# Final output stage of the attention and mixture-of-experts block: how the double-buffered stores signal completion

A Trainium2 kernel in raw Bass, reviewed for correctness before it was run.

## The reference

~~~python
import numpy as np
import jax
import jax.numpy as jnp
def _softmax(x, axis=-1):
    return jax.nn.softmax(x, axis=axis)
def _gelu(x):
    return jax.nn.gelu(x, approximate=True)
def _silu(x):
    return jax.nn.silu(x)
def _sigmoid(x):
    return jax.nn.sigmoid(x)
def _layernorm(x, axis=-1, eps=1e-05):
    m = jnp.mean(x, axis=axis, keepdims=True)
    v = jnp.var(x, axis=axis, keepdims=True)
    return (x - m) / jnp.sqrt(v + eps)
def _scatter_add(tgt, idx, src, axis=0):
    return tgt.at[idx].add(src)
def _segment_sum(src, seg, n):
    return jax.ops.segment_sum(src, seg, n)
kernel_name = 'mk_recurrent_d1_jaxref_r8_49a0fe'
def setup_inputs(seed: int=0):
    np.random.seed(seed)
    _w = jnp.asarray
    def _L0_attn_setup():
        import jax, jax.numpy as jnp
        import numpy as np
        EMBED = 128
        HEADS = 16
        SPARSITY = 4
        B, S = (2, 256)
        def _mask(seq_len):
            i = jnp.arange(seq_len)[:, None]
            j = jnp.arange(seq_len)[None, :]
            upper = j > i
            return upper | upper & ((j - i) % SPARSITY != 0)
        key = jax.random.key(seed)
        k0, k1, k2, k3, k4 = jax.random.split(key, 5)
        E = EMBED
        x = jax.random.normal(k0, (B, S, E), jnp.float32)
        in_proj_w = jax.random.normal(k1, (3 * E, E), jnp.float32) * E ** (-0.5)
        in_proj_b = jax.random.normal(k2, (3 * E,), jnp.float32) * 0.02
        out_proj_w = jax.random.normal(k3, (E, E), jnp.float32) * E ** (-0.5)
        out_proj_b = jax.random.normal(k4, (E,), jnp.float32) * 0.02
        return {'x': x, 'in_proj_w': in_proj_w, 'in_proj_b': in_proj_b, 'out_proj_w': out_proj_w, 'out_proj_b': out_proj_b}
    _L0_attn_in = _L0_attn_setup()
    def _L0_ffn_setup():
        import jax, jax.numpy as jnp
        import numpy as np
        from jax import lax
        B, L, D, E, K, DFF = (4, 256, 128, 8, 2, 256)
        key = jax.random.key(seed)
        k1, k2, k3, k4, k5 = jax.random.split(key, 5)
        s = 0.02
        return {'x': jax.random.normal(k1, (B, L, D), dtype=jnp.float32), 'Wr': jax.random.normal(k2, (D, E), dtype=jnp.float32) * s, 'Wg': jax.random.normal(k3, (E, D, DFF), dtype=jnp.float32) * s, 'Wu': jax.random.normal(k4, (E, D, DFF), dtype=jnp.float32) * s, 'Wd': jax.random.normal(k5, (E, DFF, D), dtype=jnp.float32) * s}
    _L0_ffn_in = _L0_ffn_setup()
    _d = {'L0_attn_x': _L0_attn_in['x'], 'L0_attn_in_proj_w': _L0_attn_in['in_proj_w'], 'L0_attn_in_proj_b': _L0_attn_in['in_proj_b'], 'L0_attn_out_proj_w': _L0_attn_in['out_proj_w'], 'L0_attn_out_proj_b': _L0_attn_in['out_proj_b'], 'L0_ffn_Wr': _L0_ffn_in['Wr'], 'L0_ffn_Wg': _L0_ffn_in['Wg'], 'L0_ffn_Wu': _L0_ffn_in['Wu'], 'L0_ffn_Wd': _L0_ffn_in['Wd']}
    _x0 = _d['L0_attn_x']
    _d['L0_attn_x'] = jax.random.normal(jax.random.fold_in(jax.random.key(seed), 1), (2, 1024, 128), dtype=_x0.dtype)
    del _x0
    return _d
def reference(L0_attn_x, L0_attn_in_proj_w, L0_attn_in_proj_b, L0_attn_out_proj_w, L0_attn_out_proj_b, L0_ffn_Wr, L0_ffn_Wg, L0_ffn_Wu, L0_ffn_Wd):
    def _L0_attn_ref(x, in_proj_w, in_proj_b, out_proj_w, out_proj_b):
        import jax, jax.numpy as jnp
        import numpy as np
        EMBED = 128
        HEADS = 16
        SPARSITY = 4
        B, S = (2, 256)
        def _mask(seq_len):
            i = jnp.arange(seq_len)[:, None]
            j = jnp.arange(seq_len)[None, :]
            upper = j > i
            return upper | upper & ((j - i) % SPARSITY != 0)
        b, s, e = x.shape
        h = HEADS
        d = e // h
        qkv = x @ in_proj_w.T + in_proj_b
        q, k, v = jnp.split(qkv, 3, axis=-1)
        q = q.reshape(b, s, h, d)
        k = k.reshape(b, s, h, d)
        v = v.reshape(b, s, h, d)
        scores = jnp.einsum('bqhd,bkhd->bhqk', q, k) * d ** (-0.5)
        scores = jnp.where(_mask(s)[None, None], -jnp.inf, scores)
        attn = jax.nn.softmax(scores, axis=-1)
        ctx = jnp.einsum('bhqk,bkhd->bqhd', attn, v).reshape(b, s, e)
        return ctx @ out_proj_w.T + out_proj_b
    def _L0_ffn_ref(x, Wr, Wg, Wu, Wd):
        import jax, jax.numpy as jnp
        import numpy as np
        from jax import lax
        B, L, D, E, K, DFF = (4, 256, 128, 8, 2, 256)
        Bq, Lq, Dq = x.shape
        T = Bq * Lq
        xf = x.reshape(T, Dq)
        probs = jax.nn.softmax(xf @ Wr, axis=-1)
        k_vals, k_ids = lax.top_k(probs, K)
        k_w = k_vals / jnp.sum(k_vals, axis=-1, keepdims=True)
        combine = jnp.zeros((T, probs.shape[-1]), dtype=x.dtype)
        combine = combine.at[jnp.arange(T)[:, None], k_ids].add(k_w)
        def step(acc, params):
            wg, wu, wd, ce = params
            h = jax.nn.relu(xf @ wg) * (xf @ wu)
            return (acc + ce[:, None] * (h @ wd), None)
        acc0 = jnp.zeros((T, Dq), dtype=x.dtype)
        out, _ = lax.scan(step, acc0, (Wg, Wu, Wd, combine.T))
        return out.reshape(Bq, Lq, Dq)
    x = L0_attn_x
    xn = _layernorm(x, axis=-1)
    s = _L0_attn_ref(xn, L0_attn_in_proj_w, L0_attn_in_proj_b, L0_attn_out_proj_w, L0_attn_out_proj_b)
    g = _silu(_L0_ffn_ref(xn, L0_ffn_Wr, L0_ffn_Wg, L0_ffn_Wu, L0_ffn_Wd))
    x = x + s * g
    return x
_drawn_inputs = setup_inputs
def setup_inputs(seed=0):
    import zlib
    import numpy as np
    out = dict(_drawn_inputs(seed))
    spreads = {}
    factors = {'L0_attn_in_proj_w': 8.0,
     'L0_attn_in_proj_b': 8.0,
     'L0_attn_out_proj_w': 8.0,
     'L0_attn_out_proj_b': 182.482,
     'L0_ffn_Wr': 8.0,
     'L0_ffn_Wg': 8.0,
     'L0_ffn_Wu': 8.0,
     'L0_ffn_Wd': 8.0}
    for name, (base, spread) in spreads.items():
        noise = np.random.default_rng([zlib.crc32(name.encode()), seed]).standard_normal(out[name].shape)
        drawn = base * np.exp(spread * noise) if base else spread * noise
        out[name] = jnp.asarray(drawn.astype(out[name].dtype))
    for name, factor in factors.items():
        out[name] = (out[name] * factor).astype(out[name].dtype)
    return out
~~~

## The kernel before

This version failed with a semaphore race:

~~~text
SemaphoreRace: DVE (I-1077) waits for semaphore $160 stored >= 16, which can be met by SP (I-172) (incremented it to 16) and also by SP (I-174) (incremented it to 32): on hardware the wait may pass after either.
~~~

~~~python
from contextlib import ExitStack
import concourse.bass as bass
from concourse import mybir
F32 = mybir.dt.float32
BF16 = mybir.dt.bfloat16
ALU = mybir.AluOpType
ACT = mybir.ActivationFunctionType
X = mybir.AxisListType.X
P = 128
B, S, E = 2, 1024, 128
H, D = 16, 8
G = 4
PAIRS = G // 2
UNITS = B * H // G
TILES = B * S // P
QB = S // P
CH = 512
EXPERTS, DFF = 8, 256
FC = DFF // P
TOK = B * S // UNITS
Q_PARTS = (0, 0, 0, 1, 1, 2)
K_PARTS = (0, 1, 2, 0, 1, 0)
NT = len(Q_PARTS)
ROWS = NT * D
HALF = P // 2
SLOT = 32
SCALE = float(D) ** -0.5
EPS = 1e-5
MASKED = -1e30
A_TILES = [(qb, kc, pr) for qb in range(QB) for kc in range(qb * P // CH + 1) for pr in range(PAIRS)]
B_STEPS = [(qc, kb) for qc in range(S // CH) for kb in range((qc + 1) * CH // P)]
NA, NB = len(A_TILES), len(B_STEPS)
CHUNKS = S // CH
LAST_STEP = [max(i for i, (q, _) in enumerate(B_STEPS) if q == qc) for qc in range(CHUNKS)]
NC = EXPERTS * FC
A_SLOTS = 12
A_PER = NA // A_SLOTS
M_STEPS, SILU_STEPS, CTX_STEPS = 5, 3, 2
M_COLS = 2 * 3 * PAIRS * QB
def build(nc, x, w_in, b_in, b_in_row, w_out, b_out, w_router, w_gate, w_up, w_down, out):
    q_scr = nc.dram_tensor("q_scratch", (B, P, NT, S), BF16).ap()
    k_scr = nc.dram_tensor("k_scratch", (B, P, NT, S), BF16).ap()
    ce_scr = nc.dram_tensor("combine_scratch", (EXPERTS, B * S), F32).ap()
    ctx = ExitStack()
    with ctx:
        def sb(name, shape, dt=F32):
            return ctx.enter_context(nc.sbuf_tensor(name, shape, dt))
        def sem(name):
            return ctx.enter_context(nc.semaphore(name))
        ps = ctx.enter_context(nc.psum_tensor("ps", [P, 8, CH], F32))
        x_sb = sb("x_sb", [P, TILES, E])
        xn_t = sb("xn_t", [P, B * S])
        w_in_sb = sb("w_in_sb", [P, 3 * E])
        w_out_sb = sb("w_out_sb", [P, E])
        b_qk = sb("b_qk", [P, 2])
        b_v = sb("b_v", [P, E])
        b_o = sb("b_o", [P, 1])
        wr_sb = sb("wr_sb", [P, EXPERTS])
        wg_sb = sb("wg_sb", [P, EXPERTS, DFF])
        wu_sb = sb("wu_sb", [P, EXPERTS, DFF])
        wd_sb = sb("wd_sb", [P, EXPERTS * FC, E])
        ident = sb("ident", [P, P])
        ident_h = sb("ident_h", [P, P], BF16)
        mask_q = sb("mask_q", [P, P], BF16)
        mask_k = sb("mask_k", [P, P], BF16)
        rank = sb("rank", [P, EXPERTS])
        ones_rows = sb("ones_rows", [3, 2 * S], BF16)
        q_a = sb("q_a", [P, PAIRS, S], BF16)
        k_a = sb("k_a", [P, PAIRS, 2, S], BF16)
        q_b = sb("q_b", [P, PAIRS, S], BF16)
        k_b = sb("k_b", [P, PAIRS, 2, S], BF16)
        v_all = sb("v_all", [P, UNITS, QB, G, SLOT])
        v_b = sb("v_b", [P, QB, G, SLOT])
        ce_b = sb("ce_b", [P, EXPERTS, TOK])
        x_cur = sb("x_cur", [P, TOK])
        x_ce = sb("x_ce", [P, EXPERTS, TOK])
        gate = sb("gate", [P, 2, TOK])
        hid = sb("hid", [P, 2, TOK])
        probs = sb("probs", [P, 2, G, CH])
        mx = sb("mx", [P, CHUNKS, 2, PAIRS, QB])
        neg_m = sb("neg_m", [P, 2, PAIRS, QB])
        m_rest = sb("m_rest", [P, 2, 2, PAIRS, QB])
        m_parts = sb("m_parts", [P, 2, 3, PAIRS, QB], BF16)
        m_t = sb("m_t", [M_COLS, P], BF16)
        raw_t = sb("raw_t", [P, CH])
        rsum = sb("rsum", [P, 4, G])
        ctx_n = sb("ctx_n", [P, UNITS, QB, G * D])
        ctx_row = sb("ctx_row", [P, TILES, E])
        silu_b = sb("silu_b", [P, 3, TOK])
        g_t = sb("g_t", [P, B * S])
        parts = sb("parts", [P, 2, 3, S], BF16)
        rest = sb("rest", [P, 2, S])
        stat = sb("stat", [P, 8, TILES])
        rt = sb("rt", [P, 12, TILES, EXPERTS])
        rs = sb("rs", [P, 8, TILES])
        ce_t = sb("ce_t", [P, P])
        last = x_ce[:, :, :].rearrange("p (a b) t -> p a (b t)", a=4)
        ctx_t, y_t = last[:, 0:2, :], last[:, 2:4, :]
        o_sb = ce_b[:, 0:4, :].rearrange("p (a b) t -> p a (b t)", a=2)
        x_loaded = [sem(f"x_loaded{b}") for b in range(B)]
        proj_loaded = sem("proj_loaded")
        ffn_loaded = sem("ffn_loaded")
        consts_ready = sem("consts_ready")
        pool_step = sem("pool_step")
        ones_ready = sem("ones_ready")
        ones_placed = sem("ones_placed")
        centred = sem("centred")
        squared = sem("squared")
        var_ready = sem("var_ready")
        sd_ready = sem("sd_ready")
        dve_step = sem("dve_step")
        xn_ready = sem("xn_ready")
        xn_turned = sem("xn_turned")
        xnt_ready = sem("xnt_ready")
        qk_done = sem("qk_done")
        v_done = sem("v_done")
        high_ready = sem("high_ready")
        rest_ready = sem("rest_ready")
        mid_ready = sem("mid_ready")
        low_ready = sem("low_ready")
        v_ready = sem("v_ready")
        scr_written = sem("scr_written")
        logits_done = sem("logits_done")
        logits_cut = sem("logits_cut")
        router_exp = sem("router_exp")
        combine_ready = sem("combine_ready")
        combine_turned = sem("combine_turned")
        combine_copied = sem("combine_copied")
        combine_written = sem("combine_written")
        a_loaded = sem("a_loaded")
        b_loaded = sem("b_loaded")
        m_loaded = sem("m_loaded")
        ce_loaded = sem("ce_loaded")
        xcur_ready = sem("xcur_ready")
        a_scored = sem("a_scored")
        a_reduced = sem("a_reduced")
        m_step = sem("m_step")
        m_turned = sem("m_turned")
        m_copied = sem("m_copied")
        gu_done = sem("gu_done")
        relu_done = sem("relu_done")
        hid_ready = sem("hid_ready")
        ffn_done = sem("ffn_done")
        ez_done = sem("ez_done")
        silu_step = sem("silu_step")
        b_scored = sem("b_scored")
        exp_done = sem("exp_done")
        pv_done = sem("pv_done")
        raw_copied = sem("raw_copied")
        raw_turned = sem("raw_turned")
        ctx_step = sem("ctx_step")
        ctx_gathered = sem("ctx_gathered")
        ctx_turned = sem("ctx_turned")
        ctxt_ready = sem("ctxt_ready")
        proj_done = sem("proj_done")
        y_ready = sem("y_ready")
        y_turned = sem("y_turned")
        o_ready = sem("o_ready")
        stored = sem("stored")
        block = ctx.enter_context(nc.Block())
        def span_a(i):
            qb, kc, _ = A_TILES[i]
            w = min(CH, (qb + 1) * P - kc * CH)
            return w, kc == qb * P // CH
        def span_b(i):
            qc, kb = B_STEPS[i]
            q0 = max(qc * CH, kb * P)
            return q0, (qc + 1) * CH - q0, kb * P >= qc * CH
        @block.sync
        def _(sp):
            xv = x.rearrange("b (t p) e -> b p t e", p=P)
            for b in range(B):
                sp.dma_start(x_sb[:, b * QB:(b + 1) * QB, :], xv[b]).then_inc(x_loaded[b], 16)
            sp.dma_start(w_in_sb[:, :], w_in).then_inc(proj_loaded, 16)
            sp.dma_start(b_qk[:, :], b_in[:, 0:2]).then_inc(proj_loaded, 16)
            sp.dma_start(b_v[:, :], b_in_row[:, 2 * E:3 * E].to_broadcast([P, E])).then_inc(proj_loaded, 16)
            sp.dma_start(wr_sb[:, :], w_router).then_inc(proj_loaded, 16)
            sp.dma_start(wg_sb[:, :, :], w_gate.rearrange("e d f -> d e f")).then_inc(ffn_loaded, 16)
            sp.dma_start(wu_sb[:, :, :], w_up.rearrange("e d f -> d e f")).then_inc(ffn_loaded, 16)
            sp.dma_start(wd_sb[:, :, :], w_down.rearrange("e (c f) d -> f (e c) d", f=P)).then_inc(ffn_loaded, 16)
            sp.dma_start(w_out_sb[:, :], w_out).then_inc(ffn_loaded, 16)
            sp.dma_start(b_o[:, :], b_out).then_inc(ffn_loaded, 16)
            sp.wait_ge(ones_ready, 2)
            for hh in range(2):
                r = hh * HALF + ROWS
                sp.dma_start(k_b[r:r + 3, :, hh, :], ones_rows[:, :].rearrange("r (a s) -> r a s", a=2))\
                  .then_inc(ones_placed, 16)
            for b in range(B):
                for i, (scr, parts_of) in enumerate(((q_scr, Q_PARTS), (k_scr, K_PARTS))):
                    sp.wait_ge(high_ready, 2 * b + i + 1)
                    sp.wait_ge(mid_ready, 2 * b + i + 1)
                    sp.wait_ge(low_ready, 2 * b + i + 1)
                    for t, part in enumerate(parts_of):
                        sp.dma_start(scr[b, :, t, :], parts[:, i, part, :]).then_inc(scr_written, 16)
                sp.wait_ge(scr_written, 16 * 2 * NT * (b + 1))
            q_u = q_scr.rearrange("b (g a c d) t s -> (b g) c (d t) a s", g=H // G, a=PAIRS, c=2)
            k_u = k_scr.rearrange("b (g a c d) t s -> (b g) c (d t) a s", g=H // G, a=PAIRS, c=2)
            def load_qk(q_to, k_to, n, done):
                for hh in range(2):
                    r = slice(hh * HALF, hh * HALF + ROWS)
                    sp.dma_start(q_to[r, :, :], q_u[n, hh]).then_inc(done, 16)
                    sp.dma_start(k_to[r, :, hh, :], k_u[n, hh]).then_inc(done, 16)
            def load_ce(n):
                src = ce_scr[:, bass.ts(n, TOK)].unsqueeze(0).to_broadcast([P, EXPERTS, TOK])
                sp.dma_start(ce_b[:, :, :], src).then_inc(ce_loaded, 16)
            def load_b(n):
                load_qk(q_b, k_b, n, b_loaded)
                sp.dma_start(v_b[:, :, :, :].rearrange("p k g s -> p (k g s)"),
                             v_flat[:, bass.ts(n, QB * G * SLOT)]).then_inc(b_loaded, 16)
            def load_m(n):
                sp.wait_ge(m_copied, n + 1)
                for hh in range(2):
                    r = hh * HALF + ROWS
                    sp.dma_start(q_b[r:r + 3, :, :].rearrange("r a (b q) -> r a b q", q=P),
                                 m_t[hh * M_COLS // 2:(hh + 1) * M_COLS // 2, :]).then_inc(m_loaded, 16)
            v_flat = v_all[:, :, :, :, :].rearrange("p u k g s -> p (u k g s)")
            sp.wait_ge(consts_ready, 1)
            load_qk(q_a, k_a, 0, a_loaded)
            sp.wait_ge(v_ready, B * QB // 2)
            load_b(0)
            sp.wait_ge(combine_copied, 1)
            sp.dma_start(ce_scr.rearrange("e (t k) -> (e t) k", k=P), ce_t[:, :]).then_inc(combine_written, 16)
            sp.wait_ge(combine_written, 16)
            load_ce(0)
            load_m(0)
            with sp.Fori(1, UNITS) as n:
                sp.wait_ge(a_scored, n * NA)
                load_qk(q_a, k_a, n, a_loaded)
                sp.wait_ge(xcur_ready, n * (EXPERTS + 1))
                load_ce(n)
                sp.wait_ge(pv_done, n * NB)
                load_b(n)
                load_m(n)
            ov = out.rearrange("b (t p) e -> p (b t) e", p=P)
            for c in range(B * CHUNKS):
                sp.wait_ge(o_ready, c + 1)
                sp.dma_start(ov[:, 4 * c:4 * c + 4, :], o_sb[:, c % 2, :].rearrange("p (t e) -> p t e", e=E))\
                  .then_inc(stored, 16)
            sp.wait_ge(stored, 16 * B * CHUNKS)
        @block.gpsimd
        def _(pool):
            steps = [0]
            def link(ins):
                steps[0] += 1
                ins.then_inc(pool_step, 1)
                pool.wait_ge(pool_step, steps[0])
            nc.gpsimd.memset(ident[:, :], 0.0)
            nc.gpsimd.memset(ident_h[:, :], 0.0)
            nc.gpsimd.memset(mask_q[:, :], 0.0)
            nc.gpsimd.memset(mask_k[:, :], 0.0)
            nc.gpsimd.memset(ones_rows[:, :], 1.0).then_inc(ones_ready, 1)
            for e in range(EXPERTS):
                link(nc.gpsimd.memset(rank[:, e:e + 1], float(EXPERTS - e)))
            for m in (ident, ident_h):
                nc.gpsimd.affine_select(out=m[:, :], in_=m[:, :], compare_op=ALU.not_equal, fill=1.0, base=0,
                                        pattern=[[-1, P]], channel_multiplier=1)
            nc.gpsimd.affine_select(out=mask_q[:, :], in_=mask_q[:, :], compare_op=ALU.is_ge, fill=MASKED, base=0,
                                    pattern=[[-1, P]], channel_multiplier=1)
            link(nc.gpsimd.affine_select(out=mask_k[:, :], in_=mask_k[:, :], compare_op=ALU.is_ge, fill=MASKED,
                                         base=0, pattern=[[1, P]], channel_multiplier=-1))
            nc.gpsimd.memset(k_b[:, :, :, :].bitcast(F32), 0.0)
            nc.gpsimd.memset(q_b[:, :, :].bitcast(F32), 0.0).then_inc(ones_ready, 1)
            nc.gpsimd.memset(k_a[:, :, :, :].bitcast(F32), 0.0)
            nc.gpsimd.memset(q_a[:, :, :].bitcast(F32), 0.0).then_inc(consts_ready, 1)
            for b in range(B):
                for i in range(2):
                    pool.wait_ge(rest_ready, 2 * b + i + 1)
                    if b:
                        pool.wait_ge(scr_written, 16 * 2 * NT * b)
                    nc.gpsimd.tensor_copy(parts[:, i, 1, :], rest[:, i, :]).then_inc(mid_ready, 1)
                    pool.wait_ge(mid_ready, 2 * b + i + 1)
                    nc.gpsimd.tensor_tensor(parts[:, i, 2, :], rest[:, i, :], parts[:, i, 1, :], ALU.subtract)\
                      .then_inc(low_ready, 1)
            def inputs(n):
                tok = xn_t[:, bass.ts(n, TOK)]
                nc.gpsimd.tensor_copy(x_cur[:, :], tok).then_inc(xcur_ready, 1)
                for e in range(EXPERTS):
                    nc.gpsimd.tensor_tensor(x_ce[:, e, :], tok, ce_b[:, e, :], ALU.mult).then_inc(xcur_ready, 1)
            pool.wait_ge(xnt_ready, 1)
            pool.wait_ge(ce_loaded, 16)
            inputs(0)
            with pool.Fori(1, UNITS) as n:
                pool.wait_ge(gu_done, n * NC)
                pool.wait_ge(ce_loaded, n * 16 + 16)
                inputs(n)
            for c in range(B * CHUNKS):
                b, t0 = c // CHUNKS, (c % CHUNKS) * 4
                pool.wait_ge(ctx_step, (b * (H // G) * CHUNKS + (H // G - 1) * CHUNKS + c % CHUNKS + 1) * CTX_STEPS)
                nc.gpsimd.tensor_copy(
                    ctx_row[:, 4 * c:4 * c + 4, :].rearrange("p t (g e) -> p t g e", g=H // G),
                    ctx_n[:, b * (H // G):(b + 1) * (H // G), t0:t0 + 4, :].rearrange("p g t e -> p t g e"))\
                  .then_inc(ctx_gathered, 1)
        @block.scalar
        def _(act):
            sq = probs[:, :, :, :].rearrange("p a g c -> p (a g c)")
            for b in range(B):
                act.wait_ge(centred, b + 1)
                nc.scalar.activation(sq[:, 2048 + b * 1024:2048 + (b + 1) * 1024],
                                     sq[:, b * 1024:(b + 1) * 1024], ACT.Square).then_inc(squared, 1)
                act.wait_ge(var_ready, b + 1)
                nc.scalar.activation(stat[:, 2, b * QB:(b + 1) * QB], stat[:, 1, b * QB:(b + 1) * QB], ACT.Sqrt)\
                  .then_inc(sd_ready, 1)
            for b in range(B):
                act.wait_ge(xn_turned, b + 1)
                nc.scalar.activation(xn_t[:, b * S:(b + 1) * S], ps[:, 0:2, :].rearrange("p a c -> p (a c)"),
                                     ACT.Copy).then_inc(xnt_ready, 1)
                for i in range(2):
                    act.wait_ge(qk_done, 2 * b + i + 1)
                    if b:
                        act.wait_ge(scr_written, 16 * 2 * NT * b)
                    if b == 0 and i == 0:
                        act.wait_ge(proj_loaded, 64)
                    nc.scalar.activation(parts[:, i, 0, :],
                                         ps[:, 2 + 2 * i:4 + 2 * i, :].rearrange("p a c -> p (a c)"),
                                         ACT.Identity, bias=b_qk[:, i:i + 1]).then_inc(high_ready, 1)
            act.wait_ge(logits_cut, 1)
            nc.scalar.activation(rt[:, 1, :, :], rt[:, 0, :, :], ACT.Exp).then_inc(router_exp, 1)
            act.wait_ge(combine_turned, 1)
            nc.scalar.activation(ce_t[:, :], ps[:, 1, 0:P], ACT.Copy).then_inc(combine_copied, 1)
            def feed_forward(n):
                for s in range(NC):
                    act.wait_ge(gu_done, n * NC + s + 1)
                    nc.scalar.activation(gate[:, s % 2, :], ps[:, 4 + s % 2, 0:TOK], ACT.Relu)\
                      .then_inc(relu_done, 1)
                    if s == A_SLOTS + 1:
                        act.wait_ge(m_turned, n + 1)
                        nc.scalar.activation(m_t[:, :], ps[0:M_COLS, 6, 0:P // 2].bitcast(BF16), ACT.Copy)\
                          .then_inc(m_copied, 1)
                act.wait_ge(ffn_done, n + 1)
                nc.scalar.activation(silu_b[:, 0, :], ps[:, 7, 0:TOK], ACT.Exp, scale=-1.0).then_inc(ez_done, 1)
            def exps(n):
                for s in range(NB):
                    _, w, _ = span_b(s)
                    for pr in range(PAIRS):
                        i = s * PAIRS + pr
                        act.wait_ge(b_scored, n * NB * PAIRS + i + 1)
                        k = 2 * (i % 3)
                        nc.scalar.activation(probs[:, s % 2, 2 * pr:2 * pr + 2, 0:w], ps[:, k:k + 2, 0:w],
                                             ACT.Exp, scale=SCALE).then_inc(exp_done, 1)
            feed_forward(0)
            with act.Fori(1, UNITS) as n:
                exps(n - 1)
                feed_forward(n)
            exps(UNITS - 1)
            for c in range(B * CHUNKS):
                act.wait_ge(ctx_turned, c + 1)
                if c >= 2:
                    act.wait_ge(proj_done, c - 1)
                nc.scalar.activation(ctx_t[:, c % 2, :], ps[:, 4 * (c % 2), :], ACT.Copy).then_inc(ctxt_ready, 1)
        @block.vector
        def _(dve):
            steps = [0]
            def link(ins):
                steps[0] += 1
                ins.then_inc(dve_step, 1)
                dve.wait_ge(dve_step, steps[0])
            sq = probs[:, :, :, :].rearrange("p a g c -> p (a g c)")
            nc.vector.memset(mx[:, :, :, :, :], 4 * MASKED)
            link(nc.vector.memset(v_all[:, :, :, :, :], 0.0))
            link(nc.vector.memset(v_all[:, :, :, :, D:D + 1], 1.0))
            for b in range(B):
                t = slice(b * QB, (b + 1) * QB)
                xcb = sq[:, b * 1024:(b + 1) * 1024].rearrange("p (t e) -> p t e", e=E)
                xsq = sq[:, 2048 + b * 1024:2048 + (b + 1) * 1024].rearrange("p (t e) -> p t e", e=E)
                dve.wait_ge(x_loaded[b], 16)
                link(nc.vector.tensor_reduce(stat[:, 0, t], x_sb[:, t, :], X, ALU.add))
                link(nc.vector.tensor_scalar(stat[:, 0, t], stat[:, 0, t], 1.0 / E, None, ALU.mult))
                nc.vector.tensor_tensor(xcb, x_sb[:, t, :], stat[:, 0, t].unsqueeze(2).to_broadcast([P, QB, E]),
                                        ALU.subtract).then_inc(centred, 1)
                dve.wait_ge(squared, b + 1)
                link(nc.vector.tensor_reduce(stat[:, 1, t], xsq, X, ALU.add))
                nc.vector.tensor_scalar(stat[:, 1, t], stat[:, 1, t], 1.0 / E, EPS, ALU.mult, ALU.add)\
                  .then_inc(var_ready, 1)
                dve.wait_ge(sd_ready, b + 1)
                link(nc.vector.reciprocal(stat[:, 3, t], stat[:, 2, t]))
                link(nc.vector.tensor_tensor(stat[:, 4, t], stat[:, 3, t], stat[:, 3, t], ALU.mult))
                link(nc.vector.tensor_tensor(stat[:, 5, t], stat[:, 4, t], stat[:, 1, t], ALU.mult))
                link(nc.vector.tensor_scalar(stat[:, 6, t], stat[:, 5, t], -0.5, 1.5, ALU.mult, ALU.add))
                link(nc.vector.tensor_tensor(stat[:, 7, t], stat[:, 6, t], stat[:, 3, t], ALU.mult))
                nc.vector.tensor_tensor(xcb, xcb, stat[:, 7, t].unsqueeze(2).to_broadcast([P, QB, E]), ALU.mult)\
                  .then_inc(xn_ready, 1)
            for b in range(B):
                for i in range(2):
                    dve.wait_ge(high_ready, 2 * b + i + 1)
                    if b:
                        dve.wait_ge(low_ready, i + 1)
                    nc.vector.scalar_tensor_tensor(
                        out=rest[:, i, :], in0=ps[:, 2 + 2 * i:4 + 2 * i, :].rearrange("p a c -> p (a c)"),
                        scalar=b_qk[:, i:i + 1], in1=parts[:, i, 0, :], op0=ALU.add, op1=ALU.subtract)\
                      .then_inc(rest_ready, 1)
                dve.wait_ge(v_done, b + 1)
                for g in range(H // G):
                    nc.vector.tensor_tensor(
                        v_all[:, b * (H // G) + g, :, :, 0:D],
                        ps[:, 6:8, :].rearrange("p a (t h d) -> p (a t) h d", t=4, d=D)[:, :, g * G:(g + 1) * G, :],
                        b_v[:, g * G * D:(g + 1) * G * D].rearrange("p (h d) -> p h d", d=D).unsqueeze(1)
                        .to_broadcast([P, QB, G, D]), ALU.add).then_inc(v_ready, 1)
            def wide(a):
                return a.unsqueeze(2).to_broadcast([P, TILES, EXPERTS])
            rank_w = rank[:, :].unsqueeze(1).to_broadcast([P, TILES, EXPERTS])
            dve.wait_ge(consts_ready, 1)
            dve.wait_ge(logits_done, 1)
            lg = ps[:, 0, 0:TILES * EXPERTS].rearrange("p (t e) -> p t e", e=EXPERTS)
            link(nc.vector.tensor_reduce(rs[:, 0, :], lg, X, ALU.max))
            nc.vector.tensor_tensor(rt[:, 0, :, :], lg, wide(rs[:, 0, :]), ALU.subtract).then_inc(logits_cut, 1)
            dve.wait_ge(router_exp, 1)
            p = rt[:, 1, :, :]
            link(nc.vector.tensor_reduce(rs[:, 1, :], p, X, ALU.max))
            def first_of(v, top, eq, key, at, mask):
                link(nc.vector.tensor_tensor(rt[:, eq, :, :], v, wide(rs[:, top, :]), ALU.is_equal))
                link(nc.vector.tensor_tensor(rt[:, key, :, :], rt[:, eq, :, :], rank_w, ALU.mult))
                link(nc.vector.tensor_reduce(rs[:, at, :], rt[:, key, :, :], X, ALU.max))
                link(nc.vector.tensor_tensor(rt[:, mask, :, :], rt[:, key, :, :], wide(rs[:, at, :]), ALU.is_equal))
            first_of(p, 1, 2, 3, 2, 4)
            link(nc.vector.scalar_tensor_tensor(out=rt[:, 5, :, :], in0=rt[:, 4, :, :], scalar=-2.0, in1=p,
                                                op0=ALU.mult, op1=ALU.add))
            link(nc.vector.tensor_reduce(rs[:, 3, :], rt[:, 5, :, :], X, ALU.max))
            first_of(rt[:, 5, :, :], 3, 6, 7, 4, 8)
            link(nc.vector.tensor_tensor(rs[:, 5, :], rs[:, 1, :], rs[:, 3, :], ALU.add))
            link(nc.vector.reciprocal(rs[:, 6, :], rs[:, 5, :]))
            link(nc.vector.tensor_tensor(rt[:, 9, :, :], rt[:, 4, :, :], rt[:, 8, :, :], ALU.add))
            link(nc.vector.tensor_tensor(rt[:, 10, :, :], rt[:, 9, :, :], p, ALU.mult))
            nc.vector.tensor_tensor(rt[:, 11, :, :].rearrange("p t e -> p (t e)").rearrange("p (e t) -> p t e", t=TILES),
                                    rt[:, 10, :, :], wide(rs[:, 6, :]), ALU.mult).then_inc(combine_ready, 1)
            def ctx_norm(n, qc):
                at = n * CHUNKS + qc
                dve.wait_ge(raw_turned, at + 1)
                raw = ps[:, 7, :].rearrange("p (t g s) -> p t g s", t=4, s=SLOT)
                nc.vector.reciprocal(rsum[:, :, :], raw[:, :, :, D]).then_inc(ctx_step, 1)
                dve.wait_ge(ctx_step, at * CTX_STEPS + 1)
                nc.vector.tensor_tensor(
                    ctx_f[:, bass.ts(n, QB * G * D)].rearrange("p (t g d) -> p t g d", g=G, d=D)[:, 4 * qc:4 * qc + 4],
                    raw[:, :, :, 0:D], rsum[:, :, :].unsqueeze(3).to_broadcast([P, 4, G, D]), ALU.mult)\
                  .then_inc(ctx_step, 1)
            ctx_f = ctx_n[:, :, :, :].rearrange("p u t e -> p (u t e)")
            def raw_copy(n, qc):
                dve.wait_ge(pv_done, n * NB + LAST_STEP[qc] + 1)
                nc.vector.tensor_copy(raw_t[:, :], ps[:, 6, :]).then_inc(raw_copied, 1)
            def reduce_tile(n, i):
                qb, kc, pr = A_TILES[i]
                w, _ = span_a(i)
                k = 2 * (i % 2)
                dve.wait_ge(a_scored, n * NA + i + 1)
                nc.vector.tensor_reduce(mx[:, kc, :, pr, qb], ps[:, k:k + 2, 0:w], X, ALU.max).then_inc(a_reduced, 1)
            def hidden(n, s):
                dve.wait_ge(relu_done, n * NC + s + 1)
                nc.vector.tensor_tensor(hid[:, s % 2, :], gate[:, s % 2, :], ps[:, 4 + s % 2, TOK:2 * TOK], ALU.mult)\
                  .then_inc(hid_ready, 1)
            def split_max(n):
                dve.wait_ge(a_reduced, (n + 1) * NA)
                at = n * M_STEPS
                nc.vector.tensor_tensor(neg_m[:, :, :, :], mx[:, 0], mx[:, 1], ALU.max).then_inc(m_step, 1)
                dve.wait_ge(m_step, at + 1)
                nc.vector.tensor_scalar(m_parts[:, :, 0], neg_m[:, :, :, :], -1.0, None, ALU.mult).then_inc(m_step, 1)
                dve.wait_ge(m_step, at + 2)
                nc.vector.scalar_tensor_tensor(out=m_rest[:, 0], in0=neg_m[:, :, :, :], scalar=-1.0,
                                               in1=m_parts[:, :, 0], op0=ALU.mult, op1=ALU.subtract)\
                  .then_inc(m_step, 1)
                dve.wait_ge(m_step, at + 3)
                nc.vector.tensor_copy(m_parts[:, :, 1], m_rest[:, 0]).then_inc(m_step, 1)
                dve.wait_ge(m_step, at + 4)
                nc.vector.tensor_tensor(m_parts[:, :, 2], m_rest[:, 0], m_parts[:, :, 1], ALU.subtract)\
                  .then_inc(m_step, 1)
            def silu(n):
                dve.wait_ge(ez_done, n + 1)
                at = n * SILU_STEPS
                nc.vector.tensor_scalar(silu_b[:, 1, :], silu_b[:, 0, :], 1.0, None, ALU.add).then_inc(silu_step, 1)
                dve.wait_ge(silu_step, at + 1)
                nc.vector.reciprocal(silu_b[:, 2, :], silu_b[:, 1, :]).then_inc(silu_step, 1)
                dve.wait_ge(silu_step, at + 2)
                nc.vector.tensor_tensor(g_t[:, bass.ts(n, TOK)], ps[:, 7, 0:TOK], silu_b[:, 2, :], ALU.mult)\
                  .then_inc(silu_step, 1)
            def phase_a(n, before):
                for s in range(NC):
                    if s < A_SLOTS:
                        for i in range(A_PER):
                            reduce_tile(n, s * A_PER + i)
                            if i == 0:
                                hidden(n, s)
                    else:
                        hidden(n, s)
                    if s == 0 and before is not None:
                        ctx_norm(before, CHUNKS - 1)
                    if s == A_SLOTS - 1:
                        split_max(n)
                silu(n)
            def phase_b(n):
                for qc in range(CHUNKS):
                    raw_copy(n, qc)
                    if qc < CHUNKS - 1:
                        ctx_norm(n, qc)
            phase_a(0, None)
            with dve.Fori(1, UNITS) as n:
                phase_b(n - 1)
                phase_a(n, n - 1)
            phase_b(UNITS - 1)
            ctx_norm(UNITS - 1, CHUNKS - 1)
            for c in range(B * CHUNKS):
                k = 4 * (c % 2)
                dve.wait_ge(proj_done, c + 1)
                if c >= 2:
                    dve.wait_ge(y_turned, c - 1)
                nc.vector.scalar_tensor_tensor(out=y_t[:, c % 2, :], in0=ps[:, k + 1, :], scalar=b_o[:, 0:1],
                                               in1=g_t[:, c * CH:(c + 1) * CH], op0=ALU.add, op1=ALU.mult)\
                  .then_inc(y_ready, 1)
                dve.wait_ge(y_turned, c + 1)
                if c >= 2:
                    dve.wait_ge(stored, 16 * (c - 1))
                nc.vector.tensor_tensor(o_sb[:, c % 2, :], ps[:, k + 2, :],
                                        x_sb[:, 4 * c:4 * c + 4, :].rearrange("p t e -> p (t e)"), ALU.add)\
                  .then_inc(o_ready, 1)
        @block.tensor
        def _(pe):
            sq = probs[:, :, :, :].rearrange("p a g c -> p (a g c)")
            pe.wait_ge(pool_step, EXPERTS + 1)
            for b in range(B):
                pe.wait_ge(xn_ready, b + 1)
                if b:
                    pe.wait_ge(xnt_ready, b)
                for t in range(QB):
                    mm = nc.tensor.transpose(ps[:, t // 4, (t % 4) * P:(t % 4 + 1) * P],
                                             sq[:, b * 1024 + t * E:b * 1024 + (t + 1) * E], ident[:, :])
                mm.then_inc(xn_turned, 1)
                pe.wait_ge(xnt_ready, b + 1)
                if b == 0:
                    pe.wait_ge(proj_loaded, 64)
                for i in range(2):
                    if b:
                        pe.wait_ge(rest_ready, 2 * b - 1 + i)
                    for c in range(CHUNKS):
                        mm = nc.tensor.matmul(ps[:, 2 + 2 * i + c, :], w_in_sb[:, i * E:(i + 1) * E],
                                              xn_t[:, b * S + c * CH:b * S + (c + 1) * CH], start=True, stop=True)
                    mm.then_inc(qk_done, 1)
                if b:
                    pe.wait_ge(v_ready, b * H // G)
                for t in range(QB):
                    mm = nc.tensor.matmul(ps[:, 6 + t // 4, (t % 4) * P:(t % 4 + 1) * P],
                                          xn_t[:, b * S + t * P:b * S + (t + 1) * P], w_in_sb[:, 2 * E:3 * E],
                                          start=True, stop=True)
                mm.then_inc(v_done, 1)
            for t in range(TILES):
                mm = nc.tensor.matmul(ps[:, 0, t * EXPERTS:(t + 1) * EXPERTS], xn_t[:, t * P:(t + 1) * P],
                                      wr_sb[:, :], start=True, stop=True)
            mm.then_inc(logits_done, 1)
            pe.wait_ge(combine_ready, 1)
            nc.tensor.transpose(ps[:, 1, 0:P], rt[:, 11, :, :].rearrange("p t e -> p (t e)"), ident[:, :])\
              .then_inc(combine_turned, 1)
            pe.wait_ge(rest_ready, 2 * B)
            pe.wait_ge(v_ready, B * H // G)
            pe.wait_ge(ffn_loaded, 80)
            pe.wait_ge(combine_copied, 1)
            def gate_up(n, s):
                e, c = s // FC, s % FC
                if c == 0:
                    pe.wait_ge(xcur_ready, n * (EXPERTS + 1) + e + 2)
                f = slice(c * P, (c + 1) * P)
                nc.tensor.matmul(ps[:, 4 + s % 2, 0:TOK], wg_sb[:, e, f], x_cur[:, :], start=True, stop=True)
                nc.tensor.matmul(ps[:, 4 + s % 2, TOK:2 * TOK], wu_sb[:, e, f], x_ce[:, e, :], start=True, stop=True)\
                  .then_inc(gu_done, 1)
            def down(n, s):
                pe.wait_ge(hid_ready, n * NC + s + 1)
                mm = nc.tensor.matmul(ps[:, 7, 0:TOK], wd_sb[:, s, :], hid[:, s % 2, :],
                                      start=(s == 0), stop=(s == NC - 1))
                if s == NC - 1:
                    mm.then_inc(ffn_done, 1)
            def score_a(n, i):
                qb, kc, pr = A_TILES[i]
                w, diagonal = span_a(i)
                if i >= 2:
                    pe.wait_ge(a_reduced, n * NA + i - 1)
                for hh in range(2):
                    bank = 2 * (i % 2) + hh
                    mm = nc.tensor.matmul(ps[:, bank, 0:w], q_a[:, pr, qb * P:(qb + 1) * P],
                                          k_a[:, pr, hh, kc * CH:kc * CH + w], start=True, stop=not diagonal)
                    if diagonal:
                        mm = nc.tensor.matmul(ps[:, bank, w - P:w], ident_h[:, :], mask_q[:, :],
                                              start=False, stop=True)
                mm.then_inc(a_scored, 1)
            def turn_raw(n, qc):
                pe.wait_ge(raw_copied, n * CHUNKS + qc + 1)
                for t in range(4):
                    mm = nc.tensor.transpose(ps[:, 7, t * P:(t + 1) * P], raw_t[:, t * P:(t + 1) * P], ident[:, :])
                mm.then_inc(raw_turned, 1)
            def phase_a(n, before):
                pe.wait_ge(a_loaded, n * 64 + 64)
                for s in range(NC):
                    if s < A_SLOTS:
                        score_a(n, s * A_PER)
                    gate_up(n, s)
                    if s < A_SLOTS:
                        for i in range(1, A_PER):
                            score_a(n, s * A_PER + i)
                    if s == 0 and before is not None:
                        turn_raw(before, CHUNKS - 1)
                    if s == 1 and before is not None:
                        pe.wait_ge(ctx_step, (before + 1) * CHUNKS * CTX_STEPS)
                    if s >= 1:
                        down(n, s - 1)
                    if s == A_SLOTS:
                        pe.wait_ge(m_step, (n + 1) * M_STEPS)
                        nc.tensor.transpose(ps[0:M_COLS, 6, 0:P // 2].bitcast(BF16),
                                            m_parts[:, :, :, :, :].rearrange("p c r a q -> p (c r a q)"),
                                            ident_h[:, :]).then_inc(m_turned, 1)
                down(n, NC - 1)
            def score_b(n, s, pr):
                i = s * PAIRS + pr
                _, kb = B_STEPS[s]
                q0, w, diagonal = span_b(s)
                if i >= 3:
                    pe.wait_ge(exp_done, n * NB * PAIRS + i - 2)
                for hh in range(2):
                    bank = 2 * (i % 3) + hh
                    mm = nc.tensor.matmul(ps[:, bank, 0:w], k_b[:, pr, hh, kb * P:(kb + 1) * P],
                                          q_b[:, pr, q0:q0 + w], start=True, stop=not diagonal)
                    if diagonal:
                        mm = nc.tensor.matmul(ps[:, bank, 0:P], ident_h[:, :], mask_k[:, :], start=False, stop=True)
                mm.then_inc(b_scored, 1)
            def weigh(n, s):
                qc, kb = B_STEPS[s]
                q0, w, _ = span_b(s)
                pe.wait_ge(exp_done, n * NB * PAIRS + (s + 1) * PAIRS)
                if kb == 0 and qc:
                    pe.wait_ge(raw_copied, n * CHUNKS + qc)
                for g in range(G):
                    mm = nc.tensor.matmul(ps[SLOT * g:SLOT * (g + 1), 6, CH - w:CH], v_b[:, kb, g, :],
                                          probs[:, s % 2, g, 0:w], start=(kb == 0), stop=(s == LAST_STEP[qc]))
                mm.then_inc(pv_done, 1)
            def phase_b(n):
                pe.wait_ge(ones_placed, 32)
                pe.wait_ge(b_loaded, n * 80 + 80)
                pe.wait_ge(m_loaded, n * 32 + 32)
                for s in range(NB):
                    for pr in range(PAIRS):
                        score_b(n, s, pr)
                    if s >= 1:
                        weigh(n, s - 1)
                    if s == LAST_STEP[0] + 3:
                        pe.wait_ge(silu_step, (n + 1) * SILU_STEPS)
                        turn_raw(n, 0)
                weigh(n, NB - 1)
            phase_a(0, None)
            with pe.Fori(1, UNITS) as n:
                phase_b(n - 1)
                phase_a(n, n - 1)
            phase_b(UNITS - 1)
            turn_raw(UNITS - 1, CHUNKS - 1)
            pe.wait_ge(ctx_step, UNITS * CHUNKS * CTX_STEPS)
            for c in range(B * CHUNKS):
                k = 4 * (c % 2)
                pe.wait_ge(ctx_gathered, c + 1)
                if c >= 2:
                    pe.wait_ge(ctxt_ready, c - 1)
                for t in range(4):
                    mm = nc.tensor.transpose(ps[:, k, t * P:(t + 1) * P], ctx_row[:, 4 * c + t, :], ident[:, :])
                mm.then_inc(ctx_turned, 1)
                pe.wait_ge(ctxt_ready, c + 1)
                if c >= 2:
                    pe.wait_ge(y_ready, c - 1)
                nc.tensor.matmul(ps[:, k + 1, :], w_out_sb[:, :], ctx_t[:, c % 2, :], start=True, stop=True)\
                  .then_inc(proj_done, 1)
                pe.wait_ge(y_ready, c + 1)
                if c >= 2:
                    pe.wait_ge(o_ready, c - 1)
                for t in range(4):
                    mm = nc.tensor.transpose(ps[:, k + 2, t * P:(t + 1) * P], y_t[:, c % 2, t * P:(t + 1) * P],
                                             ident[:, :])
                mm.then_inc(y_turned, 1)
def kernel(L0_attn_x, L0_attn_in_proj_w, L0_attn_in_proj_b, L0_attn_out_proj_w, L0_attn_out_proj_b,
           L0_ffn_Wr, L0_ffn_Wg, L0_ffn_Wu, L0_ffn_Wd):
    import numpy as np
    import concourse.bacc as bacc
    from concourse import mybir as mb
    from concourse.bass_utils import run_bass_kernel_spmd
    nc = bacc.Bacc("TRN2", target_bir_lowering=False, num_devices=1)
    b_in = np.ascontiguousarray(L0_attn_in_proj_b)
    arrays = {
        "x": np.ascontiguousarray(L0_attn_x),
        "w_in": np.ascontiguousarray(np.asarray(L0_attn_in_proj_w).T),
        "b_in": np.ascontiguousarray(b_in.reshape(3, -1).T),
        "b_in_row": b_in.reshape(1, -1),
        "w_out": np.ascontiguousarray(np.asarray(L0_attn_out_proj_w).T),
        "b_out": np.ascontiguousarray(L0_attn_out_proj_b).reshape(-1, 1),
        "w_router": np.ascontiguousarray(L0_ffn_Wr),
        "w_gate": np.ascontiguousarray(L0_ffn_Wg),
        "w_up": np.ascontiguousarray(L0_ffn_Wu),
        "w_down": np.ascontiguousarray(L0_ffn_Wd),
    }
    args = [nc.dram_tensor(n, a.shape, mb.dt.from_np(a.dtype), kind="ExternalInput").ap() for n, a in arrays.items()]
    out = nc.dram_tensor("out", (B, S, E), mb.dt.float32, kind="ExternalOutput").ap()
    build(nc, *args, out)
    r = run_bass_kernel_spmd(nc, [arrays], core_ids=[0])
    return r.results[0]["out"]
~~~

## The change

The kernel computes a layernorm, causal 16-head attention, a top-2 expert feed-forward with SiLU gating, and a residual add, with hand-placed semaphores across all engines. The last stage writes four 512-token chunks through a two-slot staging buffer `o_sb`. This version gives each slot its own completion semaphore, `stored[0]` and `stored[1]`. DVE then waits for exactly the store that used the slot it is about to refill, and SP drains both semaphores at the end.

~~~diff
--- before.py
+++ after.py
@@ -155,9 +155,9 @@
         proj_done = sem("proj_done")
         y_ready = sem("y_ready")
         y_turned = sem("y_turned")
         o_ready = sem("o_ready")
-        stored = sem("stored")
+        stored = [sem(f"stored{i}") for i in range(2)]
         block = ctx.enter_context(nc.Block())
         def span_a(i):
             qb, kc, _ = A_TILES[i]
             w = min(CH, (qb + 1) * P - kc * CH)
@@ -234,10 +234,11 @@
             ov = out.rearrange("b (t p) e -> p (b t) e", p=P)
             for c in range(B * CHUNKS):
                 sp.wait_ge(o_ready, c + 1)
                 sp.dma_start(ov[:, 4 * c:4 * c + 4, :], o_sb[:, c % 2, :].rearrange("p (t e) -> p t e", e=E))\
-                  .then_inc(stored, 16)
-            sp.wait_ge(stored, 16 * B * CHUNKS)
+                  .then_inc(stored[c % 2], 16)
+            for i in range(2):
+                sp.wait_ge(stored[i], 16 * B * CHUNKS // 2)
         @block.gpsimd
         def _(pool):
             steps = [0]
             def link(ins):
@@ -504,9 +505,9 @@
                                                in1=g_t[:, c * CH:(c + 1) * CH], op0=ALU.add, op1=ALU.mult)\
                   .then_inc(y_ready, 1)
                 dve.wait_ge(y_turned, c + 1)
                 if c >= 2:
-                    dve.wait_ge(stored, 16 * (c - 1))
+                    dve.wait_ge(stored[c % 2], 16 * (c // 2))
                 nc.vector.tensor_tensor(o_sb[:, c % 2, :], ps[:, k + 2, :],
                                         x_sb[:, 4 * c:4 * c + 4, :].rearrange("p t e -> p (t e)"), ALU.add)\
                   .then_inc(o_ready, 1)
         @block.tensor
~~~

## The check

The check is the build for the chip, then a run in the instruction-level simulator with its race detector on. The run must end, and the outputs must be finite and agree with the reference within bounds. The ways it can end:

A. it passes
B. a data race: two accesses to the same memory (SBUF, PSUM or DRAM) that nothing orders, a PSUM bank conflict among them
C. a semaphore race: a wait that different increments can meet, or an increment or clear that is not ordered with a wait and can change what the wait sees
D. deadlock or hang: instructions wait on each other for ever, whether the build finds the cycle, the simulator stops, or the run times out
E. NaN or inf turns up in an output or on the way
F. wrong values: finite, but they differ from the reference by more than the check allows
G. a read of memory that was never written or still holds another tile's data, or an access out of bounds
H. the build refuses the kernel: no space, an operand or instruction that the hardware rules do not allow, or a check of the builder such as low-precision accumulation
I. the chip stops the program with an error

## The review, before the run

**Changed semaphore.** `B * CHUNKS` is 4. The stores of chunks 0 and 2 raise `stored[0]`; those of chunks 1 and 3 raise `stored[1]`.

- DVE waits `stored[c % 2] >= 16 * (c // 2)`, which is 16 on `stored[0]` at c=2 and 16 on `stored[1]` at c=3.
- The only other increment of `stored[0]` is the store of chunk 2. SP issues it after `sp.wait_ge(o_ready, c + 1)` with value 3, and DVE raises `o_ready` to 3 only after its own wait on `stored[0]`. The increment to 32 therefore cannot meet the wait for 16. The same holds for chunk 3 and `stored[1]`.
- The old fault was two unordered stores in flight on one counter. Now each counter has at most one store in flight. This matches the Trainium skill's DMA page, which asks for one semaphore per in-flight slot.
- The drain waits for `16 * B * CHUNKS // 2` = 32 on each, and each receives two increments of 16.
- No use of the old scalar `stored` remains. There is one more semaphore; the earlier message numbered `stored` $160, well below 256.

**Tail buffers, c=2 and c=3.**
- `o_sb` slot: the SP store reads it, DVE rewrites it, and `stored[c % 2]` orders them. Safe.
- `ctx_t` slot: ACT rewrites it after `act.wait_ge(proj_done, c - 1)`, so the matmul of c-2 has read it. Safe.
- `y_t` slot: DVE waits `y_turned >= c - 1` before writing. Safe.
- Banks k, k+1 and k+2 are rewritten after `ctxt_ready`, `y_ready` and `o_ready` reach c-1. Each means the reader from c-2 has finished. Safe.
- Chunk 1 uses banks 4 to 6. The last `weigh` waited for every `exp_done`, and `turn_raw` waited for the last `raw_copied`. Safe.
- Bank 7 is not used in the tail.

**Aliases.** `ctx_t` and `y_t` lie over `x_ce`, whose last readers are the `gate_up` matmuls of unit 7. ACT has passed `gu_done` and `ffn_done` by then, and DVE follows PE through `proj_done`. `o_sb` lies over `ce_b`, whose last Pool read precedes the last `xcur_ready` that PE waited on. Both are safe.

**Deadlock at c=2.** DVE needs `stored[0] >= 16`, from the store that needs only `o_ready >= 1`. PE needs `o_ready >= 1` and `y_ready >= 3`, both available. There is no cycle.

**Gather.** Pool waits for `ctx_step` at 14, 16, 30 and 32. Each `ctx_norm` adds 2 over 16 calls, so these are the ends of both chunks of units 3 and 7. PE's wait for 32 matches the total.

**Earlier phases, unchanged.**
- `a_loaded` adds 64 per unit, `b_loaded` 80, `m_loaded` 32 and `ce_loaded` 16. Each next batch is issued behind a consumer's count (`a_scored`, `pv_done`, `m_copied`, `xcur_ready`), so no wait has two candidate batches.
- `scr_written` reaches 192 per batch, and SP itself waits before the second.
- Bank 7 passes from `silu` to `turn_raw` by `silu_step`, and from `ctx_norm` to `down` by `ctx_step`.
- The reported wait was in the tail, so the main loop appears to have run with the detector on.

**Numerics.** Six products of three bf16 parts keep the scores near fp32. The maximum is subtracted as three bf16 parts inside the matmul. Gate logits of a few units to tens keep `exp(-z)` finite. Router ties resolve through `rank` to the lowest index. The mask `upper | upper & ...` reduces to causal, as `mask_q` and `mask_k` encode. The column of ones at `D` gives the row sum, and columns above it are zeroed.

**Least trust.** The final output may never have been compared before, because the previous run stopped in the tail. A layout slip in `ctx_row` or `ov` would show only now. Both index as `b * 8 + t`, matching `x_sb` and `g_t`.

Chances: A 87%, B 3%, C 3%, D 1%, E 1%, F 4%, G 0.5%, H 0.4%, I 0.1%.

Forecast: A.

## The result

The version passed the check.

## Why

**What the failed run establishes.** The report has DVE waiting for 16 on a semaphore that SP raised to 16 and then to 32. DVE waits on only two kinds of semaphore raised by SP's DMAs. Each `x_loaded[b]` receives a single increment of 16, so the report must concern `stored`. The old wait `16 * (c - 1)` equals 16 only at c=2. By then DVE had released chunks 0 and 1, and nothing made SP's second store wait for the first, so both could be in flight on one counter.

The Trainium skill's DMA page explains why this is a real hazard. A DMA's 16 counts come from engines that finish independently, so a later store's early counts can fill in for an earlier store that has not landed.

**Why the split removes it.** `.then_inc(stored[c % 2], 16)` puts chunks 0 and 2 on one counter and chunks 1 and 3 on the other.

- At c=2 DVE waits `stored[0] >= 16`, and only chunk 0's store can have been issued on that counter.
- Chunk 2's store sits behind `sp.wait_ge(o_ready, c + 1)`, here 3. DVE raises `o_ready` to 3 only after passing its own wait.
- At c=3 the same argument holds for `stored[1]`, with `o_ready` at 4.

So no counter has two stores in flight, and the slot guarded is the one about to be rewritten.

**Counts.** Each counter gets 2 × 16 = 32, and SP's drain waits for `16 * B * CHUNKS // 2` = 32 on both.

**Slips that would have broken it (none was run).**
- Keeping `16 * (c - 1)` would ask for 32 on `stored[1]` at c=3. Only 16 could arrive, because chunk 3's store waits, through `o_ready`, for the DVE add that comes after that wait: a deadlock.
- Keeping the drain at `16 * B * CHUNKS` would ask for 64 on counters that stop at 32, so SP would never finish.
- Dropping DVE's wait on `stored[c % 2]` would leave the store reading `o_sb[:, c % 2, :]` unordered with DVE's rewrite: a data race.

**The rest of the tail.** `ctx_t`, `y_t` and the PSUM banks k, k+1 and k+2 also alternate by `c % 2`. Their guards are `proj_done`, `y_turned`, `ctxt_ready`, `y_ready` and `o_ready`, each at c-1. These are raised by engine instructions in program order, so one counter can serve both slots. Of the semaphores that guard the tail's buffers, only `stored` was raised by DMAs.

The aliases hold too. `ctx_t` and `y_t` reuse `x_ce` after the last `gate_up` matmuls have read it. `o_sb` reuses `ce_b` after Pool's last multiply, which is ordered through `xcur_ready`.

**What decides.** Nothing but these lines changed between the failing and the passing version, so the two runs together attribute the cure to the split. The pass also covers the earlier phases and the output values.

**What is not settled.** How near the outputs came to the bounds is not shown. Nor is it shown whether the earlier version would have given right values had its detector not stopped it.

## On a chip

No chip run is shown. The Trainium skill's ScalarE page measured `Exp` off by up to 165 ULP on trn2, and nothing shown says whether the simulator reproduces that; by the code, the top-2 choice compares values after `ACT.Exp`, so nearly tied experts could come out differently on a chip. The store ordering rests on full completion counts, which the skill's DMA page gives as the signal that data has landed.

## The review in hindsight

The forecast was right. The deciding step was: "DVE raises `o_ready` to 3 only after its own wait on `stored[0]`." It follows the loop from DVE through SP and back, and shows that the second increment of a counter cannot exist while the first is being awaited. Checking the drain at 32 on each counter closed another likely slip.

One step was thinner than it needed to be. For the setup and the main loop the review leaned partly on "The reported wait was in the tail, so the main loop appears to have run with the detector on." That is reasonable, since the report concerns a wait in the tail, but the reuse of `rest` and the early PSUM banks across `b` was left to it rather than traced, and for `parts` the review gave the count on `scr_written` and SP's wait but not the waits of its writers.

## What to carry to other kernels

When several DMAs that can be in flight together raise one semaphore, a wait for a partial total does not say which of them landed; give each buffer slot its own semaphore, as the Trainium skill's DMA page advises. After such a split, recount every wait: the per-slot threshold, the slot index and the final drain can all change. Then check, for each wait for a partial total on such a counter, that no DMA beyond that total can be issued until that wait, or another wait for the same count (as SP's own on `scr_written`), has passed.
